# A change to a kernel

A Trainium2 kernel in raw Bass. Each change is traced through the code before it is run; then its result is given, and at the end why.

## The inputs

From the reference program:

~~~python
kernel_name = 'mk_flamingo_gated_d2_seqx_r4_20b055'
~~~

The reference program's inputs, by name, type and shape:

~~~text
x: float32 [8, 256, 512]
ctx_2048: float32 [8, 256, 512]
mask_SxS2_bc0: bool [256, 256]
mask_BxS2_bk0: bool [8, 256]
g_xattn: float32 [2]
g_ffn: float32 [2]
L0_xattn_Wq: float32 [512, 512]
L0_xattn_bq: float32 [512]
L0_xattn_Wk: float32 [128, 512]
L0_xattn_bk: float32 [128]
L0_xattn_Wv: float32 [128, 512]
L0_xattn_bv: float32 [128]
L0_xattn_Wo: float32 [512, 512]
L0_xattn_bo: float32 [512]
L0_ffn_w_fc: float32 [2048, 512]
L0_ffn_w_proj: float32 [512, 2048]
L1_xattn_Wq: float32 [512, 512]
L1_xattn_Wg: float32 [512, 512]
L1_xattn_bg: float32 [512]
L1_xattn_Wkv: float32 [1024, 512]
L1_xattn_Wo: float32 [512, 512]
L1_ffn_w12: float32 [8, 512, 512]
L1_ffn_w3: float32 [8, 512, 256]
L1_ffn_router_w: float32 [8, 512]
L1_ffn_expert_bias: float32 [8]
L1_ffn_sw1: float32 [2048, 512]
L1_ffn_sw2: float32 [2048, 512]
L1_ffn_sw3: float32 [512, 2048]
~~~

## The kernel

This version passes the check below. Parts that the changes do not touch are left out, as marked.

~~~python
from contextlib import ExitStack
import concourse.bass as bass
from concourse import mybir
F32 = mybir.dt.float32
F16 = mybir.dt.float16
U8 = mybir.dt.uint8
I32 = mybir.dt.int32
ALU = mybir.AluOpType
ACT = mybir.ActivationFunctionType
AX_X = mybir.AxisListType.X
P = 128
B, S, D = 8, 256, 512
TILES = B * S // P
# ... lines 14 to 16 left out
STK = 64
H1, HD1 = 16, 32
F0 = 2048
FS, E, FR = 2048, 8, 256
TOP = 2
NT = (B * S * TOP - E) // P + E
CH = 256
# ... lines 24 to 34 left out
def flamingo(nc, a, out, phases="ABCD"):
    with ExitStack() as ctx:
# ... lines 37 to 59 left out
        bank = [ctx.enter_context(nc.psum_tensor(f"bank{i}", [P, 512], F32)) for i in range(8)]
# ... lines 61 to 176 left out
        m8 = sb("m8", [P, 2, S], U8, stack=early)
        pad8 = sb("pad8", [B, S], U8, stack=early)
        padf = sb("padf", [B, S], stack=early)
# ... lines 180 to 226 left out
        env = dict(locals())
        phase(phase_d)
def phase_a(nc, a, env):
    sem, bank, bank16, X, ident, ident16, tg = (env[k] for k in (
        "sem", "bank", "bank16", "X", "ident", "ident16", "tg"))
    wfc, wpj, scale, raw6, raw4, cut4, m8, pad8, padf = (env[k] for k in (
        "wfc", "wpj", "scale", "raw6", "raw4", "cut4", "m8", "pad8", "padf"))
    ctx_hi, ctx_lo, x_tiles, ctx_tiles = (env[k] for k in ("ctx_hi", "ctx_lo", "x_tiles", "ctx_tiles"))
    st = ExitStack()
    def sb(name, shape, dt=F32):
        return env["sb"](name, shape, dt, stack=st)
    KV = G0 * HD0
    NEG, ONE = 3 * HD0, 3 * HD0 + 1
    wqh = sb("a_wqh", [P, KC, D], F16)
    wql = sb("a_wql", [P, KC, D], F16)
    woh = sb("a_woh", [P, KC, D], F16)
    wol = sb("a_wol", [P, KC, D], F16)
    wkvh = sb("a_wkvh", [P, KC, 2 * KV], F16)
    wkvl = sb("a_wkvl", [P, KC, 2 * KV], F16)
    XTh = sb("a_xTh", [P, KC, 2, 2 * P], F16)
    XTl = sb("a_xTl", [P, KC, 2, 2 * P], F16)
    CTh = sb("a_cTh", [P, KC, 2, 2 * P], F16)
    CTl = sb("a_cTl", [P, KC, 2, 2 * P], F16)
    NST = 3
    stage = sb("a_stage", [P, NST, D])
    tern = sb("a_tern", [P, 2, D], F16)
    fbuf = sb("a_fbuf", [P, 2, D])
    fcut = sb("a_fcut", [P, 2, 2, D], F16)
    stats = sb("a_stats", [P, 2, 6])
    mv = sb("a_mv", [P, 2, 2])
    ve = sb("a_ve", [P, 2])
    rstd = sb("a_rstd", [P, 2])
    nmean = sb("a_nmean", [P, 2])
    hold = sb("a_hold", [P, 1])
    mhalf = sb("a_mhalf", [P, 2])
    part = sb("a_part", [P, 32])
    sums = sb("a_sums", [P, 2])
    ones = sb("a_ones", [P, P])
    unround = sb("a_unround", [P, 1])
    NB = 2 * D + 2 * KV
    bias = sb("a_bias", [2, NB], F16)
    brow = sb("a_brow", [1, NB])
    blow = sb("a_blow", [1, NB], F16)
    ones2 = sb("a_ones2", [2, P], F16)
    bias_of = {"q": slice(0, D), "kv": slice(D, D + 2 * KV), "o": slice(D + 2 * KV, NB)}
    madd = sb("a_madd", [P, 2, S], F16)
    maddT = sb("a_maddT", [P, 2, S], F16)
    pad = sb("a_pad", [P, 2, B, 2])
    qs = sb("a_qs", [P, 2, H0, STK], F16)
    qT = sb("a_qT", [P, 2, H0 // 2, S], F16)
    ks = sb("a_ks", [P, 2, G0, 3, STK], F16)
    kn, kp = ks[:, :, :, 0, :], ks[:, :, :, 1, :]
    kT = sb("a_kT", [P, 2, 2 * G0, S], F16)
    VW = 2 * HD0 + 1
    vv = sb("a_v", [P, 3, 2, G0, VW], F16)
    mx = sb("a_mx", [P, 2, 2, 2, H0 // 4])
    nmx = sb("a_nmx", [P, 2, 2, H0 // 2], F16)
    nT = sb("a_nT", [H0 // 2, 2, 2 * P], F16)
    NP = 4
    prob = sb("a_prob", [P, 2, D])
    ph = sb("a_ph", [P, NP, D], F16)
    pl = sb("a_pl", [P, NP, D], F16)
    rec = sb("a_rec", [P, 2, 2, 8])
    on = sb("a_on", [P, 2, 2, D])
# ... lines 291 to 297 stand in the diff
    k_bin, k_bhi, k_blo, k_bias = (sem("k_" + n) for n in ("bias_in", "bias_hi", "bias_lo", "bias"))
    x_in = [sem(f"n_x{i}") for i in range(3)]
    c_in = [sem(f"n_c{i}") for i in range(2)]
    w_in, o_in, g_tr, g_hi, g_lo = (sem("g_" + n) for n in ("in", "wo_in", "tr", "hi", "lo"))
    o_hi, o_lo, o_tp = (sem("o_" + n) for n in ("hi", "lo", "turned"))
    n_ch, n_var, n_rstd, n_nm, n_nrm, n_half = (sem("n_" + n) for n in (
        "chain", "var", "rstd", "nmean", "normed", "half"))
    c_hi, c_lo, c_wr, x_hi, x_lo = (sem("n_" + n) for n in ("chi", "clo", "cwritten", "xhi", "xlo"))
    c_tp = [sem(f"n_cturned{i}") for i in range(2)]
    x_tp = [sem(f"n_xturned{i}") for i in range(2)]
    s_in = [sem(f"t_in{i}") for i in range(NST)]
    t_use, t_mag, t_part, t_tot, t_red, t_ch = (sem("t_" + n) for n in (
        "use", "mag", "part", "tot", "red", "chain"))
    t_tp = [sem(f"t_turned{i}") for i in range(2)]
    NS = 2 * G0 * 2
    LAG = 3
    BST, BAV, BS, BM = 0, 2, 4, 6
    PQ, PK = (10, 14), (12, 16)
    TURN0, TURN1 = 19, 0
    NEG0, NEG1 = 18, 4
    OTURN, OUT = 5, (7, 8)
    NORM = LAG + 8
    NPIECE = 32
    ROUND = 12582912.0
    SUM_AT = [1, 5, 9, 13, 17, 21, 25, 29]
    CUT_AT = [1, 6, 11, 17, 23, 28]
    LAST_AT = [1, 3, 5, 7, 9, 11, 13, 15, 17, 19, 21, 23, 25, 27]
    def which(m):
        u = m % 16
        return u // 8, 4 * (m // 16) + 2 * (u // 4 % 2) + u % 2, u // 2 % 2
    def summed(b, n):
        if b < 4 and n in SUM_AT:
            return 8 * b + SUM_AT.index(n)
    def cut_piece(b, n):
        if 4 <= b < 7 and n in CUT_AT:
            return 6 * (b - 4) + CUT_AT.index(n)
        if b == 7 and n in LAST_AT:
            return 18 + LAST_AT.index(n)
    def xt_count(f):
        return 64 * (f // 2 + f % 2)
    def ct_count(f):
        return 64 * (f // 2 + 1)
    def bodies(body):
        for b in range(B):
            body(b, b % 2, b < B - 1, b < B - 2)
    def wpiece(i):
        if i < 16:
            return a["L0_ffn_w_fc"][i * P:(i + 1) * P, :]
        r, c = (i - 16) // 4, (i - 16) % 4
        return a["L0_ffn_w_proj"][r * P:(r + 1) * P, c * D:(c + 1) * D]
    def whome(i):
        if i < 16:
            return wfc[:, i // 4, :, (i % 4) * P:(i % 4 + 1) * P]
        r, c = (i - 16) // 4, (i - 16) % 4
        return wpj[:, 4 * c:4 * c + 4, r * P:(r + 1) * P]
    with nc.Block() as block:
        @block.sync
        def _(sp):
            def load_ctx(f):
                if f == 1:
                    sp.wait_ge(c_lo, 2)
                if f >= 2:
                    sp.wait_ge(x_lo, 2 * (f - 1))
                for t in range(2):
                    sp.dma_start(fbuf[:, t, :], ctx_tiles[:, 2 * f + t, :]).then_inc(c_in[t], 16)
            def place_ctx(f):
                if f >= 2:
                    sp.wait_ge(ev["KV1"], f - 1)
                for t in range(2):
                    sp.wait_ge(c_lo, 2 * f + t + 1)
                    cols = slice(t * P, (t + 1) * P)
                    sp.dma_start_transpose(CTh[:, :, f % 2, cols], fcut[:, t, 0, :]).then_inc(c_tp[f % 2], 16)
                    sp.dma_start_transpose(CTl[:, :, f % 2, cols], fcut[:, t, 1, :]).then_inc(c_tp[f % 2], 16)
                for t in range(2):
                    rows = slice((2 * f + t) * P, (2 * f + t + 1) * P)
                    sp.dma_start(ctx_hi[rows, :], fcut[:, t, 0, :]).then_inc(c_wr, 16)
                    sp.dma_start(ctx_lo[rows, :], fcut[:, t, 1, :]).then_inc(c_wr, 16)
            def place_x(f):
                if f >= 2:
                    sp.wait_ge(ev["Q1"], f - 1)
                for t in range(2):
                    sp.wait_ge(x_lo, 2 * (f - 1) + t + 1)
                    cols = slice(t * P, (t + 1) * P)
                    sp.dma_start_transpose(XTh[:, :, f % 2, cols], fcut[:, t, 0, :]).then_inc(x_tp[f % 2], 16)
                    sp.dma_start_transpose(XTl[:, :, f % 2, cols], fcut[:, t, 1, :]).then_inc(x_tp[f % 2], 16)
            def load_piece(l):
                if l >= NST:
                    sp.wait_ge(t_use, l - NST + 1)
                sp.dma_start(stage[:, l % NST, :], wpiece(l % NPIECE)).then_inc(s_in[l % NST], 16)
            def place_maxima(b, h):
                sp.wait_ge(ev["nc"], 2 * b + h + 1)
                for half in range(2):
# ... lines 390 to 395 stand in the diff
            sp.dma_start(X[:, 0:2, :], x_tiles[:, 0:2, :]).then_inc(x_in[0], 16)
            load_ctx(0)
            sp.dma_start(raw6[:, 0:4, :], a["L0_xattn_Wq"].rearrange("(r p) c -> p r c", p=P)).then_inc(w_in, 16)
            sp.dma_start(raw6[:, 4, :], a["L0_xattn_Wk"]).then_inc(w_in, 16)
            sp.dma_start(raw6[:, 5, :], a["L0_xattn_Wv"]).then_inc(w_in, 16)
            for what, c in (("q", 0), ("k", D), ("v", D + KV), ("o", D + 2 * KV)):
                w = a["L0_xattn_b" + what].rearrange("(a n) -> a n", a=1)
                sp.dma_start(brow[:, c:c + w.shape[1]], w).then_inc(k_bin, 16)
            sp.dma_start(m8[:, :, :], a["mask_SxS2_bc0"].rearrange("(t p) k -> p t k", p=P)).then_inc(k_in, 16)
            sp.dma_start(pad8[:, :], a["mask_BxS2_bk0"]).then_inc(k_in, 16)
            sp.dma_start(X[:, 2:4, :], x_tiles[:, 2:4, :]).then_inc(x_in[1], 16)
            sp.wait_ge(k_blo, 1)
            sp.dma_start(bias[1:2, :], blow[:, :]).then_inc(k_bias, 16)
            place_ctx(0)
            load_ctx(1)
            sp.dma_start(raw4[:, :, :], a["L0_xattn_Wo"].rearrange("(r p) c -> p r c", p=P)).then_inc(o_in, 16)
            place_ctx(1)
            sp.dma_start(X[:, 4:16, :], x_tiles[:, 4:16, :]).then_inc(x_in[2], 16)
            place_x(1)
            load_ctx(2)
            for r in range(KC):
                sp.wait_ge(o_lo, r + 1)
                sp.dma_start_transpose(woh[:, :, r * P:(r + 1) * P], cut4[:, r, 0, :]).then_inc(o_tp, 16)
                sp.dma_start_transpose(wol[:, :, r * P:(r + 1) * P], cut4[:, r, 1, :]).then_inc(o_tp, 16)
            place_ctx(2)
            sp.wait_ge(g_tr, 2)
# ... lines 422 to 427 stand in the diff
            for b in range(B):
                f = b + 3
# ... lines 430 to 435 stand in the diff
                        place_ctx(f)
                    if b + 1 < B and n == NEG0 + 1:
                        place_maxima(b + 1, 0)
                    if f < B and n == 22:
                        place_x(f)
                    i = summed(b, n)
                    if i is not None:
                        load_piece(i + NST)
                    i = cut_piece(b, n)
                    if i is not None:
                        place_piece(i)
                        if NPIECE + i + NST < 2 * NPIECE:
                            load_piece(NPIECE + i + NST)
            for i in range(2):
                sp.wait_ge(t_tp[i], 16 * NPIECE // 2)
            sp.wait_ge(c_wr, 64 * B)
        @block.tensor
        def _(pe):
            pe.sem_inc(ev["AV"], 4)
            def wait(n, b, count=1, per=1):
                pe.wait_ge(ev[n], b * per + count)
            def project(dst, xh, xl, w_h, w_l, b, tt, n, what):
                x = slice(tt * P, (tt + 1) * P)
                for k in range(KC):
                    env["three"](dst, xh[:, k, b % 2, x], xl[:, k, b % 2, x], w_h[:, k, :], w_l[:, k, :], k == 0, False)
                if b == 0:
                    pe.wait_ge(k_bhi, 1)
                    pe.wait_ge(k_bias, 16)
                nc.tensor.matmul(dst, ones2[:, :], bias[:, bias_of[what]], start=False, stop=True).then_inc(ev[n], 1)
            def q_of(b, tt):
                if tt:
# ... lines 467 to 473 stand in the diff
                    wait("x0", b - 3)
                project(bank[BM][:, :], XTh, XTl, wqh, wql, b, tt, f"Q{tt}", "q")
            def kv_of(b, tt):
                if tt:
                    wait("lv0", b)
                else:
                    pe.wait_ge(c_tp[b % 2], ct_count(b))
                    if b:
                        wait("ck", b - 1, 4, 4)
                    if b >= 3:
                        wait("x1", b - 3)
                project(bank[BM + 1][:, 0:2 * KV], CTh, CTl, wkvh, wkvl, b, tt, f"KV{tt}", "kv")
            def turn_q(b, tt, h):
                if h == 0 and tt == 0:
                    wait("lq0", b)
                    wait("lq1", b)
                    if b:
                        wait("nc", b - 1, 1, 2)
                else:
                    wait("cq", b, 2 * h + tt, 4)
                for j in range(8):
                    c = qs[:, tt, 16 * h + 2 * j:16 * h + 2 * j + 2, :].rearrange("p h c -> p (h c)")
                    last = nc.tensor.transpose(bank16(BM)[:, j * P:(j + 1) * P], c, ident16[:, :])
                last.then_inc(ev["tq"], 1)
            def turn_k(b, tt, h):
                if h == 0 and tt == 0:
                    wait("lk0", b)
                    wait("lk1", b)
                    wait("lv1", b)
                else:
                    wait("ck", b, 2 * h + tt, 4)
                for j in range(8):
                    c = ks[:, tt, 4 * h + j // 2, 1 - j % 2:3 - j % 2, :].rearrange("p d c -> p (d c)")
                    last = nc.tensor.transpose(bank16(BM + 1)[:, j * P:(j + 1) * P], c, ident16[:, :])
                last.then_inc(ev["tk"], 1)
            def scores(b, par, m):
                tt, g, half = which(m)
                bk = bank[BS + m % 2]
# ... lines 512 to 518 stand in the diff
                for r in range(2):
                    last = nc.tensor.matmul(bk[:, r * S:(r + 1) * S], qT[:, par, 2 * g + r, tt * P:(tt + 1) * P],
                                            kT[:, par, 2 * g + half, :], start=False, stop=True,
                                            skip_group_check=True)
                last.then_inc(ev["S"], 1)
            def turn_maxima(b, h):
                wait("nm", b, h + 1, 2)
                for tt in range(2):
                    last = nc.tensor.transpose(bank16(BM)[0:H0 // 2, tt * P:(tt + 1) * P], nmx[:, h, tt, :], ident16[:, :])
                last.then_inc(ev["nt"], 1)
            def turned_scores(b, par, n):
                g, half, kc = n // 4, n // 2 % 2, n % 2
                bk = bank[BST + n % 2]
                wait("E", b, n + 1, NS)
                if n % 16 == 0:
                    wait(f"ng{n // 16}", b, 32, 32)
                if half == 0:
                    nc.tensor.matmul(bk[:, :].rearrange("p (r k) -> p r k", r=2), ident16[:, :],
                                     maddT[:, kc, :].unsqueeze(1).broadcast_to([P, 2, S]), start=True, stop=True)
                nc.tensor.matmul(bk[:, :], kT[:, par, 2 * g + half, kc * P:(kc + 1) * P],
                                 qT[:, par, 2 * g:2 * g + 2, :].rearrange("p r q -> p (r q)"),
                                 start=False, stop=True, skip_group_check=True).then_inc(ev["ST"], 1)
            def times_v(b, n):
                g, half, kc = n // 4, n // 2 % 2, n % 2
                if n % 8 == 0:
                    wait("ON", b, g // 2 + 1, G0 // 2)
                wait("L", b, n + 3, NS)
                into = bank[BAV + g // 2 % 2]
                for r in range(2):
                    for qt in range(2):
                        c = (((qt * 2 + g % 2) * 2 + r) * 2 + half) * (HD0 + 1)
                        q = slice((2 * r + qt) * P, (2 * r + qt + 1) * P)
                        first = n % 8 == 0 and r == 0 and qt == 0
                        nc.tensor.matmul(into[:, c:c + HD0 + 1], ph[:, n % NP, q], vv[:, b % 3, kc, g, 0:HD0 + 1],
                                         start=first, stop=False, skip_group_check=True)
                        nc.tensor.matmul(into[:, c:c + HD0], ph[:, n % NP, q], vv[:, b % 3, kc, g, HD0 + 1:VW],
                                         start=False, stop=False, skip_group_check=True)
                        last = nc.tensor.matmul(into[:, c:c + HD0 + 1], pl[:, n % NP, q], vv[:, b % 3, kc, g, 0:HD0 + 1],
                                                start=False, stop=(kc == 1), skip_group_check=True)
                last.then_inc(ev["AV"], 1)
            def turn_output(b):
                wait("ON", b, G0 // 2 + 2, G0 // 2)
                for tt in range(2):
                    for k in range(KC):
                        last = nc.tensor.transpose(bank[BM + tt][:, k * P:(k + 1) * P], on[:, b % 2, tt, k * P:(k + 1) * P],
                                                   ident[:, :])
                    last.then_inc(ev[f"To{tt}"], 1)
            def output(b, tt):
                if b == 0 and tt == 0:
                    pe.wait_ge(o_tp, 16 * 2 * KC)
                wait(f"lO{tt}", b)
                for k in range(KC):
                    env["three"](bank[BM + tt][:, :], oTh[:, tt, k, :], oTl[:, tt, k, :], woh[:, k, :], wol[:, k, :],
                                 k == 0, False)
                nc.tensor.matmul(bank[BM + tt][:, :], ones2[:, :], bias[:, bias_of["o"]], start=False,
                                 stop=True).then_inc(ev[f"O{tt}"], 1)
            for t in range(2):
                pe.wait_ge(n_nrm, t + 1)
                for k in range(KC):
                    last = nc.tensor.transpose(bank[t][:, k * P:(k + 1) * P], stage[:, t, k * P:(k + 1) * P], ident[:, :])
                last.then_inc(g_tr, 1)
            pe.wait_ge(w_in, 48)
            for k in range(KC):
                for r in range(4):
                    last = nc.tensor.transpose(bank[2 + k][:, r * P:(r + 1) * P], raw6[:, r, k * P:(k + 1) * P], ident[:, :])
                last.then_inc(g_tr, 1)
            for h in range(2):
                for k in range(2):
                    for r in range(2):
                        c = (2 * k + r) * P
                        last = nc.tensor.transpose(bank[6 + h][:, c:c + P], raw6[:, 4 + r, (2 * h + k) * P:(2 * h + k + 1) * P],
                                                   ident[:, :])
                last.then_inc(g_tr, 1)
            pe.wait_ge(g_lo, 8)
            q_of(0, 0)
            pe.wait_ge(k_pad, 1)
            for t in range(2):
                last = nc.tensor.transpose(bank[0][:, t * B:(t + 1) * B], padf[:, t * P:(t + 1) * P], ident[0:B, 0:B])
            last.then_inc(k_tr, 1)
            pe.wait_ge(k_m, 1)
            for k in range(2):
                for t in range(2):
                    last = nc.tensor.transpose(bank16(1)[:, k * S + t * P:k * S + (t + 1) * P],
                                               madd[:, t, k * P:(k + 1) * P], ident16[:, :])
            last.then_inc(k_tr, 1)
            kv_of(0, 0)
            q_of(0, 1)
            kv_of(0, 1)
            for h in range(2):
                for tt in range(2):
                    turn_q(0, tt, h)
                    turn_k(0, tt, h)
            for m in range(NS):
                if m in (2, 10):
                    q_of(1, m // 8)
                if m in (6, 14):
                    kv_of(1, m // 8)
# ... lines 616 to 627 stand in the diff
                if b == 4:
                    wait("ck", b + 1, 2, 4)
                    pe.wait_ge(t_part, 1)
                    nc.tensor.matmul(bank[BM + 1][:, 0:2], ones[:, :], sums[:, :], start=True,
                                     stop=True).then_inc(t_tot, 1)
                for n in range(NS):
                    if n == 0:
                        wait("lv0", b)
                        wait("lv1", b)
                    turned_scores(b, par, n)
                    if n >= LAG:
                        times_v(b, n - LAG)
                    elif b:
# ... lines 641 to 657 stand in the diff
                            wait("ck", b + 1, 4, 4)
                        wait("nc", b, 2, 2)
                        if b >= 2:
                            wait("x1", b - 2)
                        turn_output(b - 1)
                    if b and n in OUT:
                        output(b - 1, OUT.index(n))
                    if more and n == NEG0:
                        if more2:
                            wait("lq1", b + 2)
                        elif b:
                            wait("x0", b - 1)
                        turn_maxima(b + 1, 0)
                    if not more2:
                        continue
                    for tt in range(2):
                        if n == PQ[tt]:
# ... lines 675 to 682 stand in the diff
            for n in range(NS - LAG, NS):
                times_v(B - 1, n)
            turn_output(B - 1)
            for tt in range(2):
                output(B - 1, tt)
        @block.scalar
        def _(act):
            act.sem_inc(ev["E"], 2)
            def wait(n, b, count=1, per=1):
# ... lines 692 to 699 stand in the diff
                  .then_inc(ev[f"hq{tt}"], 1)
            def high_kv(b, tt):
                wait(f"KV{tt}", b)
                if b:
                    wait("tk", b - 1, tt + 3, 4)
                k4 = bank[BM + 1][:, 0:KV].rearrange("p (g c) -> p g c", g=G0).unsqueeze(2).broadcast_to([P, G0, 2, HD0])
                p4, n4 = (t[:, tt, :, 0:3 * HD0].rearrange("p g (r c) -> p g r c", r=3)[:, :, 0:3:2, :] for t in (kp, kn))
                nc.scalar.activation(vv[:, b % 3, tt, :, 0:HD0], bank[BM + 1][:, KV:2 * KV].rearrange("p (g c) -> p g c", g=G0),
                                     ACT.Copy).then_inc(ev[f"hv{tt}"], 1)
                if b == 0:
                    act.wait_ge(k_ch, 2)
                nc.scalar.activation(ks[:, tt, :, 0:2, ONE], pad[:, tt, b:b + 1, :].broadcast_to([P, G0, 2]), ACT.Copy)
                nc.scalar.activation(p4, k4, ACT.Copy)
                nc.scalar.activation(n4, k4, ACT.Copy, scale=-1.0).then_inc(ev[f"hk{tt}"], 1)
            def take_maxima(b, h):
                wait("nt", b, h + 1, 2)
                if b:
                    act.wait_ge(ev[f"ng{h}"], 32 * b)
                nc.scalar.activation(nT[:, h, :], bank16(BM)[0:H0 // 2, 0:2 * P], ACT.Copy).then_inc(ev["nc"], 1)
            def high_output(b):
                for tt in range(2):
                    wait(f"To{tt}", b)
                    nc.scalar.activation(oTh[:, tt], bank[BM + tt][:, :].rearrange("p (k c) -> p k c", k=KC), ACT.Copy)\
                      .then_inc(ev[f"hO{tt}"], 1)
            def normal(f, t):
                act.wait_ge(n_nm, f + 1)
                if f:
                    act.wait_ge(c_lo, 2 * f + 2)
                dst = fbuf[:, t, :] if f else stage[:, t, :]
                nc.scalar.activation(dst, X[:, 2 * f + t, :], ACT.Identity, bias=nmean[:, t:t + 1],
                                     scale=rstd[:, t:t + 1]).then_inc(n_nrm, 1)
            def absolute(i):
                act.wait_ge(s_in[i % NST], 16 * (i // NST) + 16)
                if i >= 2:
                    act.wait_ge(t_use, i - 1)
                nc.scalar.activation(tern[:, i % 2, :], stage[:, i % NST, :], ACT.Abs,
                                     accum_out=part[:, i:i + 1]).then_inc(t_use, 1)
            def sign(i):
                act.wait_ge(t_mag, i + 1)
                if i >= 2:
                    act.wait_ge(t_tp[i % 2], 16 * (i // 2))
                else:
                    act.wait_ge(t_use, NPIECE - 1 + i)
                nc.scalar.activation(tern[:, i % 2, :], stage[:, (NPIECE + i) % NST, :], ACT.Sign,
                                     bias=unround[:, 0:1]).then_inc(t_use, 1)
            act.wait_ge(k_bin, 64)
            nc.scalar.activation(bias[0:1, :], brow[:, :], ACT.Copy).then_inc(k_bhi, 1)
            normal(0, 0)
            normal(0, 1)
            for g in range(8):
                act.wait_ge(g_tr, g + 1)
                if g < 2:
                    dst, src = XTh[:, :, 0, g * P:(g + 1) * P], bank[g][:, :].rearrange("p (k c) -> p k c", k=KC)
                elif g < 6:
                    dst, src = wqh[:, g - 2, :], bank[g][:, :]
                else:
                    dst, src = wkvh[:, 2 * (g - 6):2 * (g - 6) + 2, :], bank[g][:, :].rearrange("p (k c) -> p k c", k=2)
                nc.scalar.activation(dst, src, ACT.Copy).then_inc(g_hi, 1)
            for tt in range(2):
                high_q(0, tt)
                high_kv(0, tt)
            normal(1, 0)
            normal(1, 1)
            for tt in range(2):
# ... lines 764 to 769 left out
            def body(b, par, more, more2):
                for n in range(NS):
                    wait("ST", b, n + 1, NS)
                    act.wait_ge(ev["AV"], b * NS + n + 1)
                    wait("L", b, n + 1, NS)
# ... lines 775 to 784 left out
                    if more and n == NEG0:
# ... lines 786 to 798 left out
        def _(pool):
# ... lines 800 to 807 left out
            def ctx_high(f, t):
# ... lines 809 to 811 left out
                elif f:
# ... lines 813 to 853 left out
            def body(b, par, more, more2):
                for n in range(NS):
                    pool.wait_ge(ev["E"], b * NS + n + 3)
# ... lines 857 to 866 left out
        def _(dve):
            for n, credit in (("ON", 2), ("M", 2)):
                dve.sem_inc(ev[n], credit)
            def wait(n, b, count=1, per=1):
                dve.wait_ge(ev[n], b * per + count)
# ... lines 872 to 903 left out
            def low_q(b, tt):
                wait(f"hq{tt}", b)
                nc.vector.scalar_tensor_tensor(out=qs[:, tt, :, 2 * HD0:3 * HD0],
                                               in0=bank[BM][:, :].rearrange("p (h c) -> p h c", h=H0), scalar=HD0 ** -0.5,
                                               in1=qs[:, tt, :, 0:HD0], op0=ALU.mult, op1=ALU.subtract)\
                  .then_inc(ev[f"lq{tt}"], 1)
# ... lines 910 to 919 left out
            def take(b, tt, h, what):
                dst, src, n, c = (qT, BM, "tq", "cq") if what == "q" else (kT, BM + 1, "tk", "ck")
                wait(n, b, 2 * h + tt + 1, 4)
                nc.vector.tensor_copy(dst[:, b % 2, 8 * h:8 * h + 8, tt * P:(tt + 1) * P],
                                      bank16(src).rearrange("p (j q) -> p j q", j=8)).then_inc(ev[c], 1)
            def maxima(b, m):
                tt, g, half = which(m)
                h = m // 16
                wait("S", b, m + 1, NS)
                nc.vector.tensor_reduce(mx[:, h, tt, half, 2 * (g % 4):2 * (g % 4) + 2],
                                        bank[BS + m % 2][:, :].rearrange("p (r k) -> p r k", r=2), AX_X, ALU.max)\
                  .then_inc(ev["M"], 1)
                if m % 16 == 15:
                    wait("M", b, m + 3, NS)
                    if b:
                        wait("nt", b - 1, h + 1, 2)
                    nc.vector.tensor_scalar(nmx[:, h, :, :].rearrange("p t e -> p (t e)"),
                                            mx[:, h].rearrange("p t e j -> p (t e j)"), -1.0, None, ALU.mult)\
                      .then_inc(ev["nm"], 1)
            def normalise(link, b, p):
                wait("AV", b, 8 * p + 8 + NP, NS)
# ... lines 941 to 945 left out
                nc.vector.tensor_tensor(on[:, b % 2, :, p * P:(p + 1) * P].rearrange("p t (h c) -> p t h c", h=8),
                                        o[:, :, :, 0:HD0],
                                        rec[:, p % 2].unsqueeze(3).broadcast_to([P, 2, 8, HD0]), ALU.mult)\
                  .then_inc(ev["ON"], 1)
            def low_output(b):
                for tt in range(2):
                    wait(f"hO{tt}", b)
                    nc.vector.tensor_tensor(oTl[:, tt], bank[BM + tt][:, :].rearrange("p (k c) -> p k c", k=KC),
                                            oTh[:, tt], ALU.subtract).then_inc(ev[f"lO{tt}"], 1)
            def residual(b):
                for tt in range(2):
                    wait(f"O{tt}", b)
                    nc.vector.scalar_tensor_tensor(out=X[:, 2 * b + tt, :], in0=bank[BM + tt][:, :], scalar=tg[:, 0:1],
                                                   in1=X[:, 2 * b + tt, :], op0=ALU.mult, op1=ALU.add)\
                      .then_inc(ev[f"x{tt}"], 1)
            klink = Chain(dve, k_ch)
            nc.vector.memset(qs[:, :, :, :], 0.0)
            nc.vector.memset(ks[:, :, :, :, :], 0.0)
            klink(nc.vector.memset(mx[:, :, :, :, :], 0.0))
            nc.vector.memset(qs[:, :, :, ONE:ONE + 1], 1.0)
            nc.vector.memset(kp[:, :, :, NEG:NEG + 1], 1.0)
            nc.vector.memset(kn[:, :, :, NEG:NEG + 1], -1.0)
            nc.vector.memset(vv[:, :, :, :, HD0:HD0 + 1], 1.0)
            moments(0)
            mean(0)
            nc.vector.memset(ones2[:, :], 1.0)
            dve.wait_ge(k_bhi, 1)
            nc.vector.tensor_tensor(blow[:, :], brow[:, :], bias[0:1, :], ALU.subtract).then_inc(k_blo, 1)
            for g in range(8):
                dve.wait_ge(g_hi, g + 1)
                if g < 2:
                    cols = slice(g * P, (g + 1) * P)
                    dst, hi, src = XTl[:, :, 0, cols], XTh[:, :, 0, cols], bank[g][:, :].rearrange("p (k c) -> p k c", k=KC)
                elif g < 6:
                    dst, hi, src = wql[:, g - 2, :], wqh[:, g - 2, :], bank[g][:, :]
                else:
                    k = slice(2 * (g - 6), 2 * (g - 6) + 2)
                    dst, hi, src = wkvl[:, k, :], wkvh[:, k, :], bank[g][:, :].rearrange("p (k c) -> p k c", k=2)
                nc.vector.tensor_tensor(dst, src, hi, ALU.subtract).then_inc(g_lo, 1)
            dve.wait_ge(k_in, 32)
            nc.vector.tensor_scalar(padf[:, :], pad8[:, :], MASKED, None, ALU.mult).then_inc(k_pad, 1)
            nc.vector.tensor_scalar(madd[:, :, :], m8[:, :, :], MASKED, None, ALU.mult).then_inc(k_m, 1)
            dve.wait_ge(k_tr, 1)
            nc.vector.tensor_scalar(pad[:, :, :, 0], bank[0][:, 0:2 * B].rearrange("p (t b) -> p t b", t=2), -1.0, None,
                                    ALU.mult)
            klink(nc.vector.tensor_copy(pad[:, :, :, 1], bank[0][:, 0:2 * B].rearrange("p (t b) -> p t b", t=2)))
            dve.wait_ge(k_tr, 2)
            klink(nc.vector.tensor_copy(maddT[:, :, :], bank16(1)[:, 0:2 * S].rearrange("p (t q) -> p t q", t=2)))
            moments(1)
            mean(1)
            for tt in range(2):
                low_q(0, tt)
                low_kv(0, tt)
            for h in range(2):
                for tt in range(2):
                    take(0, tt, h, "q")
                    take(0, tt, h, "k")
            for m in range(NS):
                if m == 4:
                    moments(2)
                if m == 8:
                    mean(2)
                if m in (4, 12):
# ... lines 1009 to 1016 stand in the diff
            def body(b, par, more, more2):
                link = Chain(dve, ev["ch"], b * PER)
                if b == 4:
                    scales()
                for n in range(NS):
                    if b and n == 3:
                        normalise(old[0], b - 1, G0 // 2 - 1)
                    if n >= NORM and (n - NORM) % 8 == 0:
                        normalise(link, b, (n - NORM) // 8)
                    if b and n == OTURN + 1:
                        low_output(b - 1)
                    if b and n == OUT[1] + 1:
                        residual(b - 1)
                    if b + 3 < B and n == 4:
                        moments(b + 3)
                    if b + 3 < B and n == 8:
                        mean(b + 3)
                    if cut_piece(b, n) is not None:
# ... lines 1035 to 1042 stand in the diff
                        if n == PQ[tt] + 1:
# ... lines 1044 to 1051 stand in the diff
                    nc.vector.reduce_sum(sums[:, :], part[:, :].rearrange("p (m u) -> p m u", m=2), AX_X).then_inc(t_part, 1)
            old = [None]
            bodies(body)
            normalise(old[0], B - 1, G0 // 2 - 1)
            low_output(B - 1)
            residual(B - 1)
    st.close()
def phase_b(nc, a, env):
    sem, bank, X, ident, tg = (env[k] for k in ("sem", "bank", "X", "ident", "tg"))
    wfc, wpj, scale, fx, fcut, cwh, cwl = (env[k] for k in ("wfc", "wpj", "scale", "fx", "fcut", "cwh", "cwl"))
    xch, xcl, CTh, CTl, c_ct, ctx_hi, ctx_lo = (env[k] for k in ("xch", "xcl", "CTh", "CTl", "c_ct", "ctx_hi", "ctx_lo"))
    st = ExitStack()
    def sb(name, shape, dt=F32):
        return env["sb"](name, shape, dt, stack=st)
    NH = F0 // D
    HC = F0 // P
    LEAD = 4
    XTh = sb("b_xTh", [P, KC, LEAD * P], F16)
    XTl = sb("b_xTl", [P, KC, LEAD * P], F16)
    fstats = sb("b_fstats", [P, LEAD, 6])
    fmv = sb("b_fmv", [P, LEAD, 2])
    fve = sb("b_fve", [P, LEAD, 2])
    frs = sb("b_frs", [P, LEAD, 2, 2])
    fq = sb("b_fq", [P, LEAD, 3])
    h32 = sb("b_h", [P, 2, F0])
    hcut = sb("b_hcut", [P, 2, 2, F0], F16)
    hTh = sb("b_hTh", [P, 2, HC, P], F16)
    hTl = sb("b_hTl", [P, 2, HC, P], F16)
    stats = sb("b_stats", [P, 2, NH, 6])
    mv = sb("b_mv", [P, 2, 2])
    ve = sb("b_ve", [P, 2])
    rs = sb("b_rs", [P, 2, 2])
    hq = sb("b_hq", [P, 2, 3])
    mhalf = sb("b_mh", [P, 1])
    NG, RG = 5 * KC, 3
    craw = sb("b_craw", [P, RG, 4, P])
    wkv = a["L1_xattn_Wkv"]
    cw = [a["L1_xattn_Wq"], a["L1_xattn_Wg"], wkv[0:D, :], wkv[D:2 * D, :], a["L1_xattn_Wo"]]
    ORDER = [2, 3, 0, 1, 4]
    w_in = [sem(f"w_in{i}") for i in range(RG)]
    w_tr, w_hi, w_lo = (sem("w_" + n) for n in ("tr", "hi", "lo"))
    def group(g):
        return ORDER[g // KC], g % KC
    hold = sb("b_hold", [P, 1])
    b_mh, b_ch, f_var, f_rs, f_nm, f_xn, f_cl, f_hi, f_lo = (sem("bf_" + n) for n in (
        "half", "chain", "var", "rstd", "nmean", "normed", "clipped", "hi", "lo"))
    f_tp = [sem(f"bf_turned{i}") for i in range(LEAD)]
    b_up, b_ge, b_var, b_rs, b_nm, b_xn, b_cl, b_hi, b_lo, b_dn, b_out = (sem("b_" + n) for n in (
        "up", "gelu", "var", "rstd", "nmean", "normed", "clipped", "hi", "lo", "down", "out"))
    b_tp = [sem(f"b_turned{i}") for i in range(2)]
    UP, ACC = 0, 4
    WITHIN = (128.0 - 1e-6) / 128.0
    CNEXT = 13
    with nc.Block() as block:
        @block.sync
        def _(sp):
            def load_weight(g):
                if g >= RG:
                    sp.wait_ge(w_tr, g - RG + 1)
                w, k = group(g)
                sp.dma_start(craw[:, g % RG], cw[w][:, k * P:(k + 1) * P].rearrange("(r p) c -> p r c", p=P))\
                  .then_inc(w_in[g % RG], 16)
            def place_front(f):
                sp.wait_ge(f_lo, f + 1)
# ... lines 1116 to 1420 left out
def phase_c(nc, a, env):
    sem, bank, X, ident, tg = (env[k] for k in ("sem", "bank", "X", "ident", "tg"))
# ... lines 1423 to 1451 left out
    ev = {n: sem("c_" + n) for n in names}
# ... lines 1453 to 1459 left out
    with nc.Block() as block:
# ... lines 1461 to 1530 left out
        def _(pe):
            pe.wait_ge(c_one, 1)
            def wait(n, b):
                pe.wait_ge(ev[n], b + 1)
# ... lines 1535 to 1550 left out
            for b in range(B):
# ... lines 1552 to 1586 left out
                for tt in range(2):
                    wait(f"lG{tt}", b)
                    for c in range(KC):
                        qT = qq[:, c // 2, (c % 2) * 2 * P + tt * P:(c % 2) * 2 * P + (tt + 1) * P]
                        dst = bank[2 + tt][:, c * AW:(c + 1) * AW] if c < 3 else bank[6 + tt][:, 0:AW]
                        last = nc.tensor.matmul(dst, qT, kv[:, c, :], start=True, stop=True)
# ... lines 1593 to 1627 left out
            def wait(n, b):
                dve.wait_ge(ev[n], b + 1)
# ... lines 1630 to 1701 left out
def phase_d(nc, a, env):
    sem, bank, X, ident, tg, three = (env[k] for k in ("sem", "bank", "X", "ident", "tg", "three"))
# ... lines 1704 to 1709 left out
    NS = FS // CH
# ... lines 1711 to 1713 left out
    LAST = NS - 1
# ... lines 1715 to 1752 left out
    before = sb("r_before", [P, TILES, E], F32, rst)
# ... lines 1754 to 1808 left out
    for c in range(2, NS):
# ... lines 1810 to 1848 left out
        for tt in range(TPB):
# ... lines 1850 to 1871 left out
        for tt in range(TPB):
# ... lines 1873 to 1883 left out
    with nc.Block() as block:
# ... lines 1885 to 1961 left out
        def _(pe):
# ... lines 1963 to 2033 left out
            for s in range(NS * SPC):
# ... lines 2035 to 2046 left out
                elif s % SPC == 0 and s:
# ... lines 2048 to 2065 left out
            pe_down(pe, NS * SPC - 1)
        @block.scalar
        def _(act):
# ... lines 2069 to 2087 left out
            for s in range(NS * SPC):
# ... lines 2089 to 2107 left out
        def _(dve):
# ... lines 2109 to 2220 left out
            for s in range(NS * SPC):
# ... lines 2222 to 2229 left out
                elif s and s % JC == 0 and s != LAST * SPC:
# ... lines 2231 to 2268 left out
            finish(NS * BPC - 1)
# ... lines 2270 to 2275 left out
def kernel(**inputs):
# ... lines 2277 to 2286 left out
    out = nc.dram_tensor("out_x", (B, S, D), F32, kind="ExternalOutput").ap()
# ... lines 2288 to 2290 left out
~~~

## The check

Each version is built for the chip and then run in the instruction-level simulator with its race detector on. The run must end, and the outputs must be finite and agree with the reference within bounds. A version can fail by a data race, a semaphore race, a deadlock, NaN or inf, wrong values, a read of memory that it has not written, or a refusal by the build. The simulator fills memory that was never written with NaN and refuses most reads of bytes that still belong to an earlier tile.

## Change 1, to the kernel above

~~~diff
--- before.py
+++ after.py
@@ -291,7 +291,7 @@
     oTh = sb("a_oTh", [P, 2, KC, P], F16)
     oTl = sb("a_oTl", [P, 2, KC, P], F16)
     names = ("Q0", "Q1", "KV0", "KV1", "hq0", "hq1", "lq0", "lq1", "hk0", "hk1",
-             "lk0", "lk1", "hv0", "hv1", "lv0", "lv1", "tq", "tk", "cq", "ck", "S", "M", "nm",
+             "lk0", "lk1", "hv0", "hv1", "lv0", "lv1", "tq", "tq0", "tq1", "tk", "cq", "ck", "S", "M", "nm",
              "nt", "nc", "ng0", "ng1", "ST", "E", "L", "AV", "ON", "To0", "To1", "hO0", "hO1", "lO0", "lO1", "O0", "O1", "x0", "x1", "ch")
     ev = {n: sem("a_" + n) for n in names}
     k_in, k_ch, k_pad, k_tr, k_m = (sem("k_" + n) for n in ("in", "chain", "pad", "tr", "mask"))
@@ -390,6 +390,16 @@
                     r = 4 * HD0 * half + NEG
                     sp.dma_start(qT[r:r + 1, b % 2, 8 * h:8 * h + 8, :], nT[8 * half:8 * half + 8, h, :])\
                       .then_inc(ev[f"ng{h}"], 16)
+            def place_q(b, h):
+                if b >= 2:
+                    sp.wait_ge(ev["ST"], NS * (b - 2) + 16 * (h + 1))
+                for tt in range(2):
+                    sp.wait_ge(ev[f"lq{tt}"], b + 1)
+                    for u in range(2):
+                        p0 = 8 * h + 4 * u
+                        sp.dma_start_transpose(qT[:, b % 2, p0:p0 + 4, tt * P:(tt + 1) * P],
+                                               qs[:, tt, 2 * p0:2 * p0 + 8, :].rearrange("p h c -> p (h c)"))\
+                          .then_inc(ev[f"tq{h}"], 16)
             def place_piece(i):
                 sp.wait_ge(t_use, NPIECE + i + 1)
                 sp.dma_start_transpose(whome(i), tern[:, i % 2, :]).then_inc(t_tp[i % 2], 16)
@@ -422,6 +432,7 @@
             for l in range(NST):
                 load_piece(l)
             sp.wait_ge(o_tp, 16 * 2 * KC)
+            place_q(1, 0)
             place_maxima(0, 0)
             place_x(2)
             place_maxima(0, 1)
@@ -430,6 +441,10 @@
                 if f < B:
                     load_ctx(f)
                 for n in range(NS):
+                    if b + 1 < B and n == 0:
+                        place_q(b + 1, 1)
+                    if b + 2 < B and n == TURN0 + 1:
+                        place_q(b + 2, 0)
                     if b and n == NEG1 + 1:
                         place_maxima(b, 1)
                     if f < B and n == 10:
@@ -467,7 +482,7 @@
                     wait("lq0", b)
                 elif b:
                     pe.wait_ge(x_tp[b % 2], xt_count(b))
-                    wait("cq", b - 1, 4, 4)
+                    pe.wait_ge(ev["cq"], 4)
                 if tt == 0 and b >= 2:
                     wait("nc", b - 2, 2, 2)
                 if tt == 0 and b >= 3:
@@ -512,7 +527,10 @@
                 wait("M", b, m + 1, NS)
                 if m % 16 == 0:
                     wait("ck", b, 2 + m // 8, 4)
-                    wait("cq", b, 2 + m // 8, 4)
+                    if b:
+                        pe.wait_ge(ev[f"tq{m // 16}"], 64 * b)
+                    else:
+                        pe.wait_ge(ev["cq"], 2 + m // 8)
                 if half == 0:
                     nc.tensor.matmul(bk[:, :].rearrange("p (r k) -> p r k", r=2), ident16[:, :],
                                      madd[:, tt, :].unsqueeze(1).broadcast_to([P, 2, S]), start=True, stop=True)
@@ -616,12 +634,9 @@
                 if m == 18:
                     wait("lq1", 1)
                     turn_maxima(0, 0)
-                if m in (20, 24):
-                    turn_q(1, (m - 20) // 4, 0)
                 if m in (22, 26):
                     turn_k(1, (m - 22) // 4, 0)
                 scores(0, 0, m)
-            wait("cq", 1, 2, 4)
             turn_maxima(0, 1)
             pe.wait_ge(k_ch, 3)
             def body(b, par, more, more2):
@@ -641,17 +656,13 @@
                         times_v(b - 1, NS + n - LAG)
                     if more:
                         scores(b + 1, 1 - par, n)
-                        if n in (TURN1, TURN1 + 2):
-                            if b == 0 and n == TURN1:
-                                wait("nc", 0, 2, 2)
-                            turn_q(b + 1, (n - TURN1) // 2, 1)
                         if n in (TURN1 + 1, TURN1 + 3):
                             if b == 4 and n == TURN1 + 1:
                                 pe.wait_ge(t_red, 1)
                             turn_k(b + 1, (n - TURN1) // 2, 1)
                     if b and n == NEG1:
-                        if more:
-                            wait("cq", b + 1, 4, 4)
+                        if b >= 2:
+                            wait("x0", b - 2)
                         turn_maxima(b, 1)
                     if b and n == OTURN:
                         if more:
@@ -675,8 +686,6 @@
                             q_of(b + 2, tt)
                         if n == PK[tt]:
                             kv_of(b + 2, tt)
-                        if n == TURN0 + 2 * tt:
-                            turn_q(b + 2, tt, 0)
                         if n == TURN0 + 2 * tt + 1:
                             turn_k(b + 2, tt, 0)
             bodies(body)
@@ -692,8 +701,11 @@
                 act.wait_ge(ev[n], b * per + count)
             def high_q(b, tt):
                 wait(f"Q{tt}", b)
-                if b:
-                    wait("tq", b - 1, tt + 3, 4)
+                if b >= 2:
+                    act.wait_ge(ev["tq0"], 64 * (b - 1))
+                    act.wait_ge(ev["tq1"], 64 * (b - 1))
+                elif b:
+                    wait("tq", 0, tt + 3)
                 nc.scalar.activation(qs[:, tt, :, 0:2 * HD0].rearrange("p h (r c) -> p h r c", r=2),
                                      bank[BM][:, :].rearrange("p (h c) -> p h c", h=H0).unsqueeze(2)
                                      .broadcast_to([P, H0, 2, HD0]), ACT.Copy, scale=HD0 ** -0.5)\
@@ -1009,8 +1021,6 @@
                     low_q(1, m // 8)
                 if m in (8, 16):
                     low_kv(1, m // 8 - 1)
-                if m in (21, 25):
-                    take(1, (m - 21) // 4, 0, "q")
                 if m in (23, 27):
                     take(1, (m - 23) // 4, 0, "k")
                 maxima(0, m)
@@ -1035,8 +1045,8 @@
                         magnitude(cut_piece(b, n))
                     if more:
                         maxima(b + 1, n)
-                        if TURN1 <= n < TURN1 + 4:
-                            take(b + 1, (n - TURN1) // 2, 1, "qk"[(n - TURN1) % 2])
+                        if n in (TURN1 + 1, TURN1 + 3):
+                            take(b + 1, (n - TURN1) // 2, 1, "k")
                     if not more2:
                         continue
                     for tt in range(2):
@@ -1044,8 +1054,8 @@
                             low_q(b + 2, tt)
                         if n == PK[tt] + 1:
                             low_kv(b + 2, tt)
-                    if TURN0 <= n < TURN0 + 4:
-                        take(b + 2, (n - TURN0) // 2, 0, "qk"[(n - TURN0) % 2])
+                    if n in (TURN0 + 1, TURN0 + 3):
+                        take(b + 2, (n - TURN0) // 2, 0, "k")
                 old[0] = link
                 if b == 3:
                     dve.wait_ge(t_use, NPIECE)
~~~

### Trace

1. Hunks in order.
- Names: `tq0` and `tq1` are added to `ev`.
- SP helper: `place_q(b, h)` does DMA transposes from `qs` to `qT[:, b % 2, ...]` and adds 16 each to `tq{h}`.
- SP prologue: `place_q(1, 0)` goes before `place_maxima(0, 0)`.
- SP body: `place_q(b + 1, 1)` at n=0 and `place_q(b + 2, 0)` at n=20.
- `q_of`, tt=0: the `cq` wait becomes the constant 4.
- `scores`: for b≥1 the `cq` wait becomes `tq{m//16}` ≥ 64b.
- PE prologue: `turn_q(1, *, 0)` at m=20, 24 and `wait("cq", 1, 2, 4)` before `turn_maxima(0, 1)` go.
- PE body: `turn_q(b+1, *, 1)` with its `nc` wait goes, the `cq` wait at NEG1 becomes `x0`, and `turn_q(b+2, *, 0)` goes.
- ACT `high_q`: the `tq` wait becomes `tq0`/`tq1` for b≥2 and `tq` ≥ tt+3 for b=1.
- DVE: the "q" takes for blocks ≥1 go, in prologue and body.

2. Is the new transpose legal and the right shape? The four matmul columns of a head give 64 columns (STK), so `qs[:, tt, 2*p0:2*p0+8, :]` is [128, 512] F16. The destination is [128, 4, 128] F16 in SBUF. It has the form of the existing `XTh[:, :, f % 2, cols]` from `fcut[:, t, 0, :]`, 512 columns to four blocks of 128. The dtype is 2-byte, partitions are a multiple of 16, and the issuer is SP (HWDGE). p0 takes 0, 4 for h=0 and 8, 12 for h=1, and pair j covers heads 2j, 2j+1, as in `turn_q`. Values match.

3. Counts of `tq{h}`. One call gives 2·2·16 = 64, and calls start at b=1, so block b ends at 64b. `scores(1, 0)` waits 64, `scores(7, 16)` waits 448. Could a later call's partial completions fill an earlier wait? `place_q(b+1, h)` waits `lq{tt}` ≥ b+2, which follows `high_q(b+1)`, and that waits both sems at 64b for b+1≥2. All 64b have landed first, so the full count is meant each time.

4. Is `qs` overwritten while being transposed? For b≥2 `high_q` waits 64(b-1) on both halves; for b=1 the readers are PE's `turn_q(0, ...)`, and tq ≥ 3 or 4 covers tile tt. DVE's `low_q` follows `hq`. The reads are ordered.

5. `qT` reuse. `place_q(b, h)` for b≥2 waits ST ≥ 32(b-2)+16(h+1). For b=2, h=0: 16, and `turned_scores(0, 0..15)` reads g 0..3, pairs 0..7, exactly the overwritten ones. For h=1: 32. Row NEG is written by both the transpose (a zero) and `place_maxima`. `place_maxima(b, h)` waits nc ≥ 2b+h+1, which follows `nm`, all 16 maxima of that half, and scores that waited `tq{h}` ≥ 64b. The transpose lands first. The opposite pair, old NEG rows against `place_q(b+2, h)`, is ordered because ST followed the `ng{h}` wait of 32(b+1).

6. Deadlock in SP's order? Prologue: `place_q(1, 0)` needs lq0, lq1 ≥ 2, from `q_of(1, 0/1)` at m=2, 10 and `low_q` at m=4, 12; none of these needs `place_maxima(0, 0)`. Body b: `place_q(b+1, 1)` at n=0 needs ST ≥ 32b, which is the end of body b-1; PE needs it at n=16. `place_q(b+2, 0)` at n=20 needs lq1(b+2), from `q_of` at n=14, whose x was placed at n=22 of the previous body (`place_x(2)` in the prologue for b=0). `place_maxima(b+1, 0)` at n=19 is fed by PE's `turn_maxima` at n=18. No cycle shows in the printed lines.

7. The bank BM now. Its writers are `q_of`, `turn_maxima`, `turn_output` and `output`; the removed `turn_q` carried waits between them. Body b: `q_of(b+2, 0)` at n=10 waits nc ≥ 2(b+1) and x0 ≥ b for b≥1, covering `turn_maxima(b, 1)` and `output(b-1, 0)`. `turn_maxima(b+1, 0)` at n=18 waits lq1(b+2), or x0(b-1) late. `turn_output(b-1)` at n=5 waits nc ≥ 2b+2. The constant cq ≥ 4 covers DVE's takes of block 0, the only ones left from BM.

8. `turn_maxima(b, 1)` at n=4, b≥1, overwrites what `turn_maxima(b, 0)` left at n=18 of body b-1, which ACT reads in `take_maxima(b, 0)`. What orders that ACT read? The old chain was `turn_q(b+1, 0, 0)` with nc ≥ 2b+1. Now: `turned_scores(b, par, 0)` at n=0 waits `ng0` ≥ 32(b+1), whose DMAs followed nc ≥ 2b+1. PE passes this before n=4, so the body is ordered.

9. The same pair for b=0 is in the prologue, before any `turned_scores`. `turn_maxima(0, 0)` at m=18 writes `bank16(BM)[0:16, 0:256]` and increments nt to 1. ACT's `take_maxima(0, 0)` waits nt ≥ 1, reads `bank16(BM)[0:H0 // 2, 0:2 * P]`, and increments nc to 1. After the m loop, `turn_maxima(0, 1)` writes the same bytes.
Before the change `turn_q(1, 0, 0)` at m=20 held `wait("nc", 0, 1, 2)`, i.e. nc ≥ 1, on the same engine. That block is gone, as is the `cq` wait.
What remains on PE from m=19 on: `scores` waits M, ck(0) and cq (block 0); `turn_k(1, 0, 0)` at m=22 waits lk0, lk1, lv1 ≥ 2; `turn_k(1, 1, 0)` waits ck; then nm ≥ 2.

10. Does any of those carry nc ≥ 1 transitively? M and nm come from DVE `maxima(0, m)`, which waits S, M, and for b=0 not even nt. ck comes from `take(1, ..., "k")`, which waits tk from PE. lk/lv come from `low_kv(1, tt)` after ACT's `high_kv(1, tt)`; that could help only if ACT ran `take_maxima(0, 0)` before `high_kv(1, 1)`. ACT lines 764 to 769 are left out; the visible `for tt in range(2):` heads them, and nothing printed shows such an order. SP waits nc ≥ 1 in `place_maxima(0, 0)`, but PE does not wait on `ng0` until body 0. No printed increment carries it.
So PE may write BM, partitions 0..15, while ACT reads it: same bank and quadrant, which the Trainium skill's PSUM page describes as `PSUM_COLLISION`, needing a semaphore.

11. Remaining place: body b=0 lost `wait("nc", 0, 2, 2)` with its `turn_q`; `q_of(2, 0)` at n=10 waits nc ≥ 2 itself, so it closes. The two additional semaphores are small against the 256 on the core, of which some are reserved, though the total cannot be formed.

12. Forecast: counts, shapes and `qT` ordering hold; the one unclosed pair is ACT's read in `take_maxima(0, 0)` against PE's write in `turn_maxima(0, 1)` on bank 6, in the prologue. Timing likely keeps values right, but nothing printed orders the two, so a data race report is expected first. The hidden ACT lines are the remaining doubt.

Verdict before the run: it fails with a data race (chance of passing: 17 in 100).

### Result

The version failed with a data race.

~~~text
PsumBankConflict: PSUM bank conflict (core 0): PE WRITE(bank6) and the earlier Activation READ(bank6) both use PSUM bank 6, partitions 0-31, and nothing orders them: the earlier instruction is Activation instruction #35 and engine PE is only synchronized with Activation instructions through #34.
Prior Instruction I-6890 : ACT Activation wait:S[a_nt]>=1 out=[dt.float16@a_nT_set:[[512, 16], [1, 256]]] in=[dt.float16@bank6_set:[[1024, 16], [1, 256]], 0, 1, 0] func=ActivationFunctionType.Copy  update:S[a_nc]++1
Current Instruction I-992 :  PE Matmult wait:S[a_nm]>=2 out=[dt.float16@bank6_set:[[1024, 16], [1, 128]]] in=[dt.float16@ident16_set:[[128, 128], [1, 128]], dt.float16@a_nmx_set+32:[[64, 128], [1, 16]]] start_tensor_calc=True stop_tensor_calc=True is_transpose=True tile_size=(128, 32) tile_position=(0, 0) 
~~~

## Trying a fix

Step 9 found this fault. PE instruction I-992, with its `a_nm` >= 2 wait, is `turn_maxima(0, 1)`; Activation instruction #35 is `take_maxima(0, 0)`, which increments `a_nc`. PE is synchronized only through #34. Restore nc >= 1 before the second bank 6 write.

~~~diff
--- before.py
+++ after.py
@@ -638,4 +638,5 @@
                     turn_k(1, (m - 22) // 4, 0)
                 scores(0, 0, m)
+            wait("nc", 0, 1, 2)
             turn_maxima(0, 1)
             pe.wait_ge(k_ch, 3)
~~~

The wait asks for nc >= 1, the increment on the ACT read itself, so PE writes bank 6 only after it. The old `turn_q(1, 0, 0)` held the same wait earlier, and its producer needs only nt >= 1, so no new cycle is expected. Later bank 6 pairs are covered by waits such as `ng0`, `lq1`, `nc` or `x0`, and the 64b counts hold. A fault in left-out lines or in the new transposes could still show. Chance of passing: 84 in 100.

The patched version passed the check.

The pass confirms that nc >= 1 before `turn_maxima(0, 1)` leaves no pair that the check refuses; the patched version was not run on a chip. The patch cures the fault: PE's write now follows ACT's read. It gives up only an overlap that was never safe and keeps the DMA transposes of `qs`. The printed code shows no other place to mend: `ng0` at n=0 orders the same pair in later blocks.

## Why change 1 failed

The deciding rule, from the message, is that two engines which use one PSUM bank and the same 32 partitions must be ordered. Before the change, `turn_q(1, 0, 0)` at m=20 supplied that order: it held `wait("nc", b - 1, 1, 2)`, which is nc ≥ 1, ahead of `turn_maxima(0, 1)` on the same engine.

On a chip the Trainium skill's PSUM page says overlapping accesses raise `PSUM_COLLISION` and readers mostly get wrong data. A PE write that lands before the read would also replace the maxima. Whether they overlap in time on a chip was not run.

The trace in hindsight. The forecast was right, by the true cause. Steps 9 and 10 decided it: step 9 found the removed nc ≥ 1, and step 10 looked for another path back to ACT's read and found none.

Step 2 has one false phrase, "The four matmul columns of a head give 64 columns". The width of a head in `qs` is STK = 64, and 8 heads give 512; its result stands. Step 7's list of the writers of BM is short: in the prologue `turn_q(0, ...)` and the `raw6` transposes into `bank[6 + h]` also write bank 6. Its conclusion about the body stands. Step 8 gives `turn_q(b+1, 0, 0)` as the old chain, but for b=7 there was no such call, and `ng0` already ordered that pair before the change. Step 9 wrongly lists the `ck` and `cq` waits of `scores` among those from m=19 on: they stand under `if m % 16 == 0`, so they run at m=0 and m=16 only, and from m=19 on `scores` waits for M alone. The conclusion of each step stands.

Step 10 rested in part on ACT's left-out lines 764 to 769, and the message settles that doubt. The pass of the patched version agrees with steps 3 to 8 and 11 as far as the check sees. Step 11 formed no semaphore total; the patched version was built and simulated, so that doubt is settled too.

To carry over. When a change deletes a block of an engine's instructions, list each wait inside it and find, prologue included, which later accesses of that engine relied on it and whether another wait still orders them.
